# A change to a kernel

A Trainium2 kernel in raw Bass for eight cores. Each change is traced through the code before it is run; then its result is given, and at the end why.

## The inputs

From the reference program:

~~~python
kernel_name = 'mk_perceiver_d1_seqx_r2_bfb7d6'
~~~

The reference program's inputs, by name, type and shape, before any split over the cores:

~~~text
x: float32 [16, 64, 512]
ctx_768: float32 [16, 512, 384]
L0_xattn_Wq: float32 [512, 512]
L0_xattn_bq: float32 [512]
L0_xattn_Wk: float32 [384, 512]
L0_xattn_bk: float32 [512]
L0_xattn_Wv: float32 [384, 512]
L0_xattn_bv: float32 [512]
L0_xattn_Wo: float32 [512, 512]
L0_xattn_bo: float32 [512]
L0_attn_w_qkv: float32 [512, 3072]
L0_attn_w_out: float32 [1024, 512]
L0_attn_b_out: float32 [512]
L0_attn_ln_gamma: float32 [512]
L0_attn_ln_beta: float32 [512]
L0_ffn_W_fc: float32 [2048, 512]
L0_ffn_b_fc: float32 [2048]
L0_ffn_A_fc: float32 [16, 512]
L0_ffn_B_fc: float32 [2048, 16]
L0_ffn_W_proj: float32 [512, 2048]
L0_ffn_b_proj: float32 [512]
L0_ffn_A_proj: float32 [16, 2048]
L0_ffn_B_proj: float32 [512, 16]
~~~

## The kernel

This version passes the check below. Parts that the changes do not touch are left out, as marked.

~~~python
from contextlib import ExitStack
import numpy as np
import concourse.bass as bass
from concourse import mybir
from concourse.alu_op_type import AluOpType as ALU
ACT = mybir.ActivationFunctionType
F32 = mybir.dt.float32
F32R = mybir.dt.float32r
I32 = mybir.dt.int32
X, XY = mybir.AxisListType.X, mybir.AxisListType.XY
CORES = 8
P = 128
DMA = 16
BANK = 512
SBUF_FROM, SBUF_TO = 16512, 229144
B, Q, S, D, C = 2, 64, 512, 512, 384
TOK = B * Q
DC, CC, SC = D // P, C // P, S // P
# ... lines 19 to 21 left out
G = INNER // P
F = 2048
FT = F // P
R = 16
LR = 32
# ... lines 27 to 32 left out
VW = DH + 1
# ... lines 34 to 37 left out
LORA = 2.0
NORM_EPS = (1e-5, 1e-5, 1e-6, 1e-5)
PIECES = (4, 5, 0, 1, 2, 3)
class Arena:
    def __init__(self, nc, at, to):
        self.nc, self.at, self.to = nc, at, to
    def place(self, name, shape, dtype=F32):
        size = 4 * int(np.prod(shape[1:]))
        t = self.nc.alloc_sbuf_tensor_at(name, shape, dtype, offset=self.at)
        self.last = self.at
        self.at += -(-size // 32) * 32
        assert self.at <= self.to, (name, self.at, self.to)
        return t
    def over(self, name, shape, dtype):
        return self.nc.alloc_sbuf_tensor_at(name, shape, dtype, offset=self.last)
def perceiver(nc, a, out):
    with ExitStack() as st:
        def sem(name):
            return st.enter_context(nc.semaphore(name))
        pairs = [st.enter_context(nc.psum_tensor(f"banks{i}", [P, 2, BANK], F32)) for i in range(4)]
        keep = Arena(nc, SBUF_FROM, SBUF_TO)
        place = keep.place
        resid = place("resid", [P, D])
        ident = place("ident", [P, P])
        ones = place("ones", [P, P])
# ... lines 63 to 69 stand in the diff
        variance, power = place("variance", [P, 1]), place("power", [P, 1])
        stats, moments, rstd = place("stats", [P, 2, 6]), place("moments", [P, 2]), place("rstd", [P, 1])
        nansum = place("nansum", [P, NANS])
        isnan, anynan = place("isnan", [P, NANS]), place("anynan", [P, 1])
# ... lines 74 to 82 left out
        wmax, allmax, wscale, winv, wtwice = (place(n, [P, 2]) for n in ("wmax", "allmax", "wscale", "winv", "wtwice"))
        spread_max = place("spread_max", [P, P])
        hscale, unscale = place("hscale", [P, 1]), place("unscale", [P, LR])
        no_use = place("no_use", [P, 1])
        aT_raw = place("aT_raw", [P, DC + FT, R])
        mid_at = keep.at
# ... lines 89 to 96 stand in the diff
        xT_high, xT_low = act_of.place("xT_high", [P, DC, TOK], F32R), act_of.place("xT_low", [P, DC, TOK], F32R)
# ... lines 98 to 104 stand in the diff
        assert act_of.at <= first_pieces.at
        h_rows = first_pieces.place("h_rows", [P, F])
        bfc_raw = first_pieces.over("bfc_raw", [3 * LR, F], F32)
        b_fc = first_pieces.place("b_fc", [3 * LR, F], F32R)
        ffw_at = keep.at
        wfc_raw = place("wfc_raw", [P, DC, F])
        wfc = keep.over("wfc", [P, DC, F], F32R)
        wpj_raw = place("wpj_raw", [P, FT, D + 2 * R])
        wpj = keep.over("wpj", [P, FT, D + 2 * R], F32R)
        early = Arena(nc, ffw_at, keep.at)
# ... lines 115 to 124 left out
        work_at = keep.at
# ... lines 126 to 129 left out
        qT = cross.place("qT", [P, DC, TOK])
        at = cross.over("at", [P, DC, B, Q], F32)
# ... lines 132 to 135 left out
        latent = Arena(nc, work_at, work_to)
        wout = latent.place("wout", [P, G, D])
        qkT = latent.place("qkT", [P, 2 * G, TOK])
        lvals = [latent.place(f"lvals{b}", [P, LHEADS // 2, 2, DH]) for b in range(B)]
        lprobs = latent.place("lprobs", [P, G, 4, Q])
# ... lines 141 to 154 stand in the diff
        lora_loaded, bfc_loaded, bpj_loaded, stored = sem("lora_loaded"), sem("bfc_loaded"), sem("bpj_loaded"), sem("stored")
        ident_ready, ones_set, consts_set = sem("ident_ready"), sem("ones_set"), sem("consts_set")
        wk_high, wk_low, ctx_high, ctx_low, wv_high, wv_low = (sem(n) for n in ("wk_high", "wk_low", "ctx_high", "ctx_low", "wv_high", "wv_low"))
        mean_ready = sem("mean_ready")
        half_seen, moments_ready, eps_added, rstd_ready, xn_ready, xn_turned, xnT_ready = sem("half_seen"), sem("moments_ready"), sem("eps_added"), sem("rstd_ready"), sem("xn_ready"), sem("xn_turned"), sem("xnT_ready")
        q_ready, bq_scaled, q_biased, q_is_high, q_spread = sem("q_ready"), sem("bq_scaled"), sem("q_biased"), sem("q_is_high"), sem("q_spread")
        unit_ready, k_high, k_low, v_ready = sem("unit_ready"), sem("k_high"), sem("k_low"), sem("v_ready")
        scores_ready, rawmax_ready, max_ready, exp_done, clamped = (sem(n) for n in ("scores_ready", "rawmax_ready", "max_ready", "exp_done", "clamped"))
        turned, pv_ready, sum_inverted, out_taken = (sem(n) for n in ("turned", "pv_ready", "sum_inverted", "out_taken"))
# ... lines 164 to 174 stand in the diff
        a_high, a_low, bfc_high, bpj_high, bfc_low, bpj_low = (sem(n) for n in ("a_high", "a_low", "bfc_high", "bpj_high", "bfc_low", "bpj_low"))
        u_ready, u_step, u_packed, u_summed = (sem(n) for n in ("u_ready", "u_step", "u_packed", "u_summed"))
# ... lines 177 to 183 stand in the diff
        SEEN_BESIDE_BY_ACT = {1: (2,), 2: (3,), 3: (4,), 4: (5,), 6: (8,), 7: (9,), 8: (12,), 9: (13,)}
        SEEN_BESIDE_BY_DVE = {0: 0, 6: 6, 8: 10}
        WK_PARTS = slice(0, P), slice(P, 2 * P), slice(2 * P, D)
        def own(e):
            return slice(64 * e, 64 * e + 64)
        def unit_bank(w):
            return (U + S_ps)[w] if w < DC else U[w % 2]
# ... lines 191 to 206 left out
        def latent_values(k, b, e):
            to = lvals[b][64 * e:64 * e + 64, 8 * k:8 * k + 8, e, :]
            return to, S_ps[k][64 * b:64 * b + 64, :].rearrange("p (j e d) -> p j e d", j=8, e=2)[:, :, e, :]
        def all_maxima(w):
            return (S_ps[1], S_ps[0])[w][:, 0:P]
# ... lines 212 to 223 left out
        def _(sp):
            sp.dma_start(wk_raw[:, :, WK_PARTS[0]], a["wk"][:, :, WK_PARTS[0]]).then_inc(wk_loaded[0], DMA)
            for c in range(CC):
                sp.dma_start(ctx_raw[0][:, c, :], a["ctx"][:, 0, c, :]).then_inc(ctx0_loaded[c], DMA)
            for i in (1, 2):
                sp.dma_start(wk_raw[:, :, WK_PARTS[i]], a["wk"][:, :, WK_PARTS[i]]).then_inc(wk_loaded[i], DMA)
            sp.dma_start(resid[:], a["x"]).then_inc(x_loaded, DMA)
            sp.dma_start(col_biases[:], a["col_biases"]).then_inc(cols_loaded, DMA)
# ... lines 232 to 253 stand in the diff
                sp.dma_start(wfc_raw[:, i, :], a["wfc"][:, i, :]).then_inc(wfc_loaded[i], DMA)
            sp.wait_ge(scores_ready, B * PAIRS)
            sp.dma_start(wout[:], a["wout"]).then_inc(wout_loaded, DMA)
            sp.wait_ge(piece_ready, 2)
            sp.dma_start(bfc_raw[:], a["b_fc"]).then_inc(bfc_loaded, DMA)
            for i in range(4):
                sp.dma_start(wpj_raw[:, 4 * i:4 * i + 4, 0:D], a["wpj"][:, 4 * i:4 * i + 4, :]).then_inc(wpj_loaded[i], DMA)
            sp.wait_ge(piece_ready, 6)
            sp.dma_start(bpj_raw[:], a["b_pj"]).then_inc(bpj_loaded, DMA)
            for i in range(2):
                sp.wait_ge(o_ready, i + 1)
                cols = output_half(i)
                sp.dma_start(out[:, cols], o_rows[:, cols]).then_inc(stored, DMA)
            sp.wait_ge(stored, 2 * DMA)
        @block.gpsimd
        def _(pool):
            pool.memset(ident[:], 0.0).then_inc(ident_ready, 1)
            pool.wait_ge(ident_ready, 1)
            pool.affine_select(out=ident[:], in_=ident[:], compare_op=ALU.not_equal, fill=1.0, base=0,
# ... lines 273 to 277 left out
            for b in range(B):
                pool.memset(vals[b][:, :, :, DH:VW], 1.0).then_inc(consts_set, 1)
            pool.wait_ge(consts_set, 6)
            def invert_deviation(k):
# ... lines 282 to 296 stand in the diff
                pool.tensor_tensor(octet(o), octet(o), rowsum[o % 2][:].unsqueeze(3).to_broadcast((P, 4, 2, Q)), ALU.mult).then_inc(lnormed, 1)
            def fc_whole(i):
                pool.wait_ge(fc_rounded, 2 * i + 2)
                pool.tensor_scalar(wfc[:, i, :], wfc_raw[:, i, :], -MAGIC, 1.0, ALU.add, ALU.mult).then_inc(fc_ready, 1)
            lnormalise(0)
            lnormalise(1)
            fc_whole(0)
            lnormalise(2)
            lnormalise(3)
            fc_whole(1)
# ... lines 307 to 315 stand in the diff
        @block.scalar
        def _(act):
            def see_rest(i):
                k = seen(i)[1]
# ... lines 320 to 322 left out
            def unit(w):
# ... lines 324 to 328 left out
                else:
                    act.copy(vals[b][:, u, :, 0:DH], unit_bank(w)[:].rearrange("p (h d) -> p h d", h=HEADS)).then_inc(v_ready, 1)
            def take_norm(k):
                for half in range(2):
                    act.wait_ge(xn_turned, 2 * k + half + 1)
                    act.copy(xnT[:, 2 * half:2 * half + 2, :], turned_norm(half)).then_inc(xnT_ready, 1)
# ... lines 335 to 341 left out
            def high_keys_weights(part):
                act.wait_ge(wk_loaded[part], DMA)
                act.copy(wkh[:, :, WK_PARTS[part]], wk_raw[:, :, WK_PARTS[part]]).then_inc(wk_high, 1)
# ... lines 345 to 350 left out
            act.wait_ge(cols_loaded, DMA)
# ... lines 352 to 356 left out
            act.copy(wvh[:], wv_raw[:]).then_inc(wv_high, 1)
# ... lines 358 to 363 left out
            for r in range(4):
                act.copy(high_queries(r, r), queries(r)).then_inc(q_is_high, 1)
# ... lines 366 to 371 left out
            def copy_turned(n):
                act.wait_ge(turned, n + 1)
                act.wait_ge(pv_ready, n - 1)
                act.copy(probsT[n % 2][:], T_ps[n % 2][:]).then_inc(copied_by_act, 1)
            unit(5)
            for n in range(B * PAIRS):
                exponentials(n)
                if n > BY_SCALAR:
                    copy_turned(n - 1)
                for w in BESIDE.get(n, ()):
                    unit(w)
# ... lines 383 to 393 stand in the diff
                act.copy(qkT[:, 4 * i:4 * i + 4, :], by_chunk((S_ps + T_ps)[k][:])).then_inc(piece_copied, 1)
            def values(k):
                act.wait_ge(piece_ready, 5 + k)
                act.wait_ge(lvals_zeroed, B)
                for b, e in ((0, 0), (0, 1), (1, 0), (1, 1)):
                    to, bank = latent_values(k, b, e)
                    act.copy(to, bank).then_inc(lvals_ready, 1)
# ... lines 401 to 404 left out
            def copy_lturned(o):
                act.wait_ge(lturned, o + 1)
                act.copy(lprobsT[:, 4 * o:4 * o + 4, :], by_chunk(T_ps[o % 2][:])).then_inc(lturned_copied, 1)
            def take_louts(half):
                act.wait_ge(lpv_ready, half + 1)
                act.copy(louts[:, 4 * half:4 * half + 4, :], by_chunk(S_ps[half][:])).then_inc(louts_ready, 1)
            def fc_round(i, halves=(0, 1)):
                cols = slice(halves[0] * F // 2, (halves[-1] + 1) * F // 2)
                act.activation(wfc_raw[:, i, cols], wfc_raw[:, i, cols], ACT.Copy, scale=winv[:, 0:1], bias=MAGIC).then_inc(fc_rounded, len(halves))
# ... lines 414 to 433 left out
            act.copy(aT[:, :, 0:R], aT_raw[:, 0:DC]).then_inc(a_high, 1)
            act.copy(wpj[:, :, D:D + R], aT_raw[:, DC:]).then_inc(a_high, 1)
# ... lines 436 to 441 left out
            for half in range(2):
                act.copy(b_fc[:, half * F // 2:(half + 1) * F // 2], bfc_raw[:, half * F // 2:(half + 1) * F // 2]).then_inc(bfc_high, 1)
            act.wait_ge(bpj_loaded, DMA)
            act.copy(b_pj[:], bpj_raw[:]).then_inc(bpj_high, 1)
# ... lines 446 to 448 left out
            for half in range(2):
                act.wait_ge(xn_turned, 4 + half + 1)
                act.copy(xT_high[:, 2 * half:2 * half + 2, :], turned_norm(half)).then_inc(xT_is_high, 1)
# ... lines 452 to 454 left out
            def gelu(k):
                act.wait_ge(h_ready, k + 1)
                act.activation(h_rows[:, k * BANK:(k + 1) * BANK], (U + S_ps)[k][:], ACT.Gelu, scale=hscale[:]).then_inc(gelu_done, 1)
            def high(k):
                act.wait_ge(h_turned, k + 1)
                act.copy(h_high[:, 4 * k:4 * k + 4, :], by_chunk((T_ps + U)[k][:])).then_inc(h_is_high, 1)
# ... lines 461 to 470 left out
        def _(dve):
            def half_statistics(src, half):
                dve.bn_stats(stats[:, half, :], src).then_inc(half_seen, 1)
            def moments_of_halves(k):
# ... lines 475 to 477 left out
                dve.tensor_scalar(variance[:], moments[:, 1:2], NORM_EPS[k], None, ALU.add).then_inc(eps_added, 1)
            def statistics(k):
# ... lines 480 to 482 left out
                dve.wait_ge(rstd_ready, k + 1)
            def normalise():
                for half in range(2):
                    cols = slice(half * D // 2, (half + 1) * D // 2)
                    dve.tensor_scalar(xn[:, cols], resid[:, cols], moments[:, 0:1], rstd[:], ALU.subtract, ALU.mult).then_inc(xn_ready, 1)
            def low(dst, raw, high, done):
                dve.tensor_tensor(dst, raw, high.bitcast(F32), ALU.subtract).then_inc(done, 1)
# ... lines 490 to 496 left out
            def see_rest(i):
# ... lines 498 to 502 left out
                dve.scalar_tensor_tensor(first[:], first[:], 0.0, second[:], ALU.mult, ALU.mult, accum_out=nansum[:, at_k:at_k + 1]).then_inc(seen_by_dve, 1)
            dve.memset(ones[:], 1.0).then_inc(ones_set, 1)
# ... lines 505 to 516 left out
            dve.wait_ge(cols_loaded, DMA)
            dve.tensor_scalar(bqs[:], bq, SCALE, None, ALU.mult).then_inc(bq_scaled, 1)
# ... lines 519 to 529 left out
            def maximum(n):
                dve.wait_ge(scores_ready, n + 1)
                dve.tensor_reduce(rawmax[n % 2][:], S_ps[n % 2][:], X, ALU.max, negate=True).then_inc(rawmax_ready, 1)
# ... lines 533 to 544 left out
            def take_outputs(g):
# ... lines 546 to 550 left out
                for e in range(2):
                    rows = slice(64 * e, 64 * e + 64)
                    dst = outs[rows, b, half * P:(half + 1) * P].rearrange("p (h e) -> p h e", h=4)
                    dve.tensor_tensor(dst, o[rows, :, e, 0:DH], rsum[rows].unsqueeze(2).to_broadcast((64, 4, DH)), ALU.mult).then_inc(out_taken, 1)
            def bias_outputs(g):
# ... lines 556 to 558 left out
                dve.tensor_tensor(at[:, chunks, b, :], U[b][:, half * P:(half + 1) * P].rearrange("p (k q) -> p k q", k=2),
                                  bv[:, chunks].unsqueeze(2).to_broadcast((P, 2, Q)), ALU.add).then_inc(at_biased, 1)
            def choose(chunks, batches):
                shape = (P, chunks.stop - chunks.start, batches.stop - batches.start, Q)
                dve.copy_predicated(at[:, chunks, batches], T_ps[0][:, 0:1].bitcast(I32).unsqueeze(1).unsqueeze(2).to_broadcast(shape),
                                    uniform[:, chunks, batches].unsqueeze(3).to_broadcast(shape)).then_inc(at_ready, 1)
            N = B * PAIRS
            maximum(0)
            for n in range(N):
# ... lines 568 to 574 left out
                if n == 0:
                    dve.wait_ge(ctx_high, 2 * CC)
                    low(ctl[1][:], ctx_raw[1][:], cth[1][:], ctx_low)
                    dve.tensor_scalar(ctxmean[:], ctxsum[:], 1.0 / S, None, ALU.mult).then_inc(mean_ready, 1)
# ... lines 579 to 582 left out
                if n == 12:
                    dve.wait_ge(uniform_summed, 1)
                    dve.tensor_copy(uniform_rows[:], U[0][0:B, :]).then_inc(uniform_copied, 1)
                if n == 14:
# ... lines 587 to 589 left out
                    dve.tensor_tensor(uniform[:], U[0][:, DC * Q:DC * Q + DC * B].rearrange("p (k b) -> p k b", k=DC), bv.unsqueeze(2).to_broadcast((P, DC, B)), ALU.add).then_inc(uniform_ready, 1)
# ... lines 591 to 595 left out
            dve.tensor_reduce(anynan[:], isnan[:], X, ALU.max).then_inc(nan_step, 1)
# ... lines 597 to 599 left out
            dve.wait_ge(at_biased, 3)
            choose(slice(0, 2), slice(0, 2))
            choose(slice(2, 4), slice(0, 1))
            take_outputs(3)
# ... lines 604 to 610 stand in the diff
                dve.tensor_tensor(resid[:, cols], y_banks[half][:, 0:D // 2], resid[:, cols], ALU.add).then_inc(x_ready, 1)
                dve.wait_ge(x_ready, half + 1)
                half_statistics(resid[:, cols], half)
# ... lines 614 to 621 stand in the diff
                dve.tensor_reduce(rowmax[o % 2][:], s, X, ALU.max).then_inc(lmax_ready, 1)
                dve.wait_ge(lmax_ready, o + 1)
                dve.tensor_tensor(octet(o).rearrange("p g r k -> p r g k"), s, rowmax[o % 2][:].unsqueeze(3).to_broadcast((P, 2, 4, Q)), ALU.subtract).then_inc(shifted, 1)
            def lsum(o):
# ... lines 626 to 628 left out
                dve.tensor_reduce(rowsum[o % 2][:], octet(o), X, ALU.add).then_inc(lsum_ready, 1)
                dve.wait_ge(lsum_ready, o + 1)
                dve.reciprocal(rowsum[o % 2][:], rowsum[o % 2][:]).then_inc(lsum_inverted, 1)
            def part_max(w, i, raw, loaded, axes=X):
# ... lines 633 to 644 left out
            def whole_max(w):
                dve.wait_ge(part_seen, 4 * w + 4)
                dve.tensor_reduce(wmax[:, w:w + 1], absmax[:, w, :], X, ALU.max).then_inc(wmax_ready, 1)
                dve.wait_ge(wmax_ready, w + 1)
                dve.tensor_scalar(spread_max[:], ident[:], wmax[:, w:w + 1], None, ALU.mult).then_inc(max_spread, 1)
            def scales(w):
                dve.wait_ge(allmax_turned, w + 1)
                dve.tensor_reduce(allmax[:, w:w + 1], all_maxima(w), X, ALU.max).then_inc(allmax_ready, 1)
                dve.wait_ge(allmax_ready, w + 1)
                dve.tensor_scalar(wscale[:, w:w + 1], allmax[:, w:w + 1], 1.0 / QMAX, None, ALU.mult).then_inc(scale_step, 1)
# ... lines 655 to 657 left out
                dve.tensor_scalar(wtwice[:, w:w + 1], winv[:, w:w + 1], LORA, None, ALU.mult).then_inc(scale_step, 1)
            def low_rows(k):
                dve.wait_ge(bfc_high, k + 1)
                rows, cols = slice(2 * LR, 3 * LR), slice(k * F // 2, (k + 1) * F // 2)
                low(b_fc[rows, cols], bfc_raw[rows, cols], b_fc[rows, cols], bfc_low)
# ... lines 663 to 677 left out
            low(aT[:, :, R:2 * R], aT_raw[:, 0:DC], aT[:, :, 0:R], a_low)
            low(wpj[:, :, D + R:D + 2 * R], aT_raw[:, DC:], wpj[:, :, D:D + R], a_low)
            pj_part(3)
            whole_max(1)
            scales(1)
            for half in range(2):
# ... lines 684 to 690 stand in the diff
            dve.wait_ge(y2_step, 2)
            dve.wait_ge(rstd_ready, 3)
            dve.wait_ge(beta_added, 1)
            dve.scalar_tensor_tensor(resid[:], y_rows[:], rstd[:], resid[:], ALU.mult, ALU.add).then_inc(x_ready, 1)
            dve.wait_ge(x_ready, 3)
            for half in range(2):
                half_statistics(resid[:, half * D // 2:(half + 1) * D // 2], half)
            moments_of_halves(3)
            for half in range(2):
                cols = slice(half * D // 2, (half + 1) * D // 2)
                dve.tensor_scalar(xn[:, cols], resid[:, cols], moments[:, 0:1], None, ALU.subtract).then_inc(xn_ready, 1)
            fc_last_whole()
            for half in range(2):
                dve.wait_ge(xT_is_high, half + 1)
                low(xT_low[:, 2 * half:2 * half + 2, :], turned_norm(half), xT_high[:, 2 * half:2 * half + 2, :], xT_is_low)
# ... lines 706 to 715 stand in the diff
                dve.wait_ge(u_step, 3 * w + 3)
                low(u[LR:2 * LR, :], u_raw[:], u[0:LR, :], u_packed)
# ... lines 718 to 724 stand in the diff
            pj_whole(2)
            for k in range(4):
                if k == 1:
                    pj_whole(3)
                dve.wait_ge(h_is_high, k + 1)
# ... lines 730 to 740 stand in the diff
                dve.wait_ge(z_ready, i + 1)
                dve.scalar_tensor_tensor(o_rows[:, cols], (S_ps[1], O_ps[1])[i][:, 0:D // 2], wscale[:, 1:2], (o_rows, resid)[i][:, cols], ALU.mult, ALU.add).then_inc(o_ready, 1)
        @block.tensor
        def _(pe):
            def unit(w):
# ... lines 746 to 748 left out
                cols = slice(u * P, (u + 1) * P)
                if kind == "keys":
                    ops = [(l[:, c, cols], r[:, c, :]) for c in range(CC) for l, r in ((wkh, cth[b]), (wkl, cth[b]), (wkh, ctl[b]))]
                else:
                    ops = [(l[:, c, cols], r[:, c, :]) for c in range(CC) for l, r in ((cth[b], wvh), (cth[b], wvl), (ctl[b], wvh))]
# ... lines 754 to 759 left out
                for k, (l, r) in enumerate(ops):
                    if w == 0 and k % 3 == 0:
                        pe.wait_ge(ctx_low, k // 3 + 1)
                    mm = pe.matmul(unit_bank(w)[:], l, r, start=(k == 0), stop=(k == len(ops) - 1))
                mm.then_inc(unit_ready, 1)
            def turn_norm(k):
                for half in range(2):
                    pe.wait_ge(xn_ready, 2 * k + half + 1)
                    for c in range(2):
                        at_c = (2 * half + c) * P
                        mm = pe.transpose(norm_banks[half][:, c * P:(c + 1) * P], xn[:, at_c:at_c + P], ident[:])
                    mm.then_inc(xn_turned, 1)
            def keep_warm(times, bank=S_ps[1]):
                for _ in range(times):
                    pe.matmul(bank[:, 0:P], ones[:], ones[:], start=True, stop=True)
# ... lines 775 to 783 left out
            for m in range(DC):
                for c in range(DC):
                    mm = pe.matmul(T_ps[0][:, m * P:(m + 1) * P], wq[:, c, m * P:(m + 1) * P], xnT[:, c, :], start=(c == 0), stop=(c == DC - 1))
            mm.then_inc(q_ready, 1)
            unit(3)
            unit(4)
            def scores(n):
# ... lines 791 to 798 left out
                pe.matmul(S_ps[n % 2][:], q_low[:, j, b, :], keys[b][:, j, :], start=False, stop=True).then_inc(scores_ready, 1)
            def turn_probs(n):
# ... lines 801 to 803 left out
                for c in range(SC):
                    mm = pe.transpose(T_ps[n % 2][:, c * P:(c + 1) * P], probs[n % 2][:, c * P:(c + 1) * P], ident[:])
                mm.then_inc(turned, 1)
            def weighted_values(n):
# ... lines 808 to 812 left out
                for c in range(SC):
                    pair = vals[b][:, c].rearrange("p (g e j) d -> p g j e d", g=2, e=2)[:, j // 4, j % 4]
                    mm = pe.matmul(O_ps[g % 2][:, (j % 4) * 2 * VW:(j % 4 + 1) * 2 * VW], probsT[n % 2][:, c * P:(c + 1) * P], pair,
                                   start=(c == 0), stop=(c == SC - 1))
                mm.then_inc(pv_ready, 1)
            def turn_outputs(g):
                b, half = g // 2, g % 2
                pe.wait_ge(out_taken, 2 * (g + 1))
                pe.transpose(U[b][:, half * P:(half + 1) * P], outs[:, b, half * P:(half + 1) * P], ident[:]).then_inc(outs_turned, 1)
            def uniform_values(c):
                pe.wait_ge(mean_ready, 1)
                pe.wait_ge(*used_up(len(UNITS) - 2))
                mm = pe.matmul(U[0][0:B, :], ctxmean[:, c, :], wv_raw[:, c, :], start=(c == 0), stop=(c == CC - 1))
                if c == CC - 1:
                    mm.then_inc(uniform_summed, 1)
            def turn_uniform():
                pe.wait_ge(uniform_copied, 1)
                for k in range(DC):
                    mm = pe.transpose(U[0][:, DC * Q + k * B:DC * Q + (k + 1) * B], uniform_rows[:, k * P:(k + 1) * P], ident[0:B, 0:B])
# ... lines 832 to 838 stand in the diff
            scores(0)
            unit(5)
            for n in range(N):
                if n + 1 < N:
# ... lines 843 to 845 left out
                if n >= 13:
                    pe.wait_ge(*used_up(len(UNITS) - 1))
                    keep_warm(2, U[1])
# ... lines 849 to 857 left out
                    turn_outputs(1)
            turn_probs(N - 1)
            weighted_values(N - 2)
            turn_outputs(2)
# ... lines 862 to 867 stand in the diff
            turn_outputs(3)
            project_attention(1, range(0, 2))
# ... lines 870 to 876 stand in the diff
                pe.wait_ge(wqkv_loaded[PIECES[k]], DMA)
                for m in range(4):
                    for c in range(DC):
                        if k == 0 and m == 0 and c % 2 == 0:
                            pe.wait_ge(xnT_ready, 2 + c // 2 + 1)
                        mm = pe.matmul((S_ps + T_ps)[k][:, m * P:(m + 1) * P], wqkv[:, PIECES[k], c, m * P:(m + 1) * P], xnT[:, c, :], start=(c == 0), stop=(c == DC - 1))
                    if m == 3:
                        mm.then_inc(piece_ready, 1)
            def values(k, beside=None):
                pe.wait_ge(wqkv_loaded[PIECES[4 + k]], DMA)
                pe.wait_ge(piece_copied, k + 1)
                for c in range(DC):
                    mm = pe.matmul(S_ps[k][:], xnT[:, c, :], wqkv[:, PIECES[4 + k], c, :], start=(c == 0), stop=(c == DC - 1))
                    if c == DC - 1:
                        mm.then_inc(piece_ready, 1)
                    if beside is not None and c == 1:
# ... lines 893 to 898 stand in the diff
                for pair in range(2):
                    for g in range(4 * half, 4 * half + 4):
                        for i in range(2):
                            rows = slice(32 * (2 * pair + i), 32 * (2 * pair + i) + 32)
                            for b in range(B):
                                toks = slice(b * Q, (b + 1) * Q)
                                mm = pe.matmul(lscore_banks[pair][64 * b:64 * b + 64, i, g * Q:(g + 1) * Q], qkT[rows, g, toks], qkT[rows, G + g, toks], start=True, stop=True)
                    mm.then_inc(lscores_ready, 1)
            def turn_maxima(w):
                pe.wait_ge(max_spread, w + 1)
                pe.matmul(all_maxima(w), ones[:], spread_max[:], start=True, stop=True).then_inc(allmax_turned, 1)
            def turn_lprobs(o):
# ... lines 911 to 913 left out
                for i in range(4):
                    mm = pe.transpose(T_ps[o % 2][:, i * P:(i + 1) * P], octet(o)[:, i].rearrange("p r k -> p (r k)"), ident[:])
                mm.then_inc(lturned, 1)
            def lweighted(k):
                pe.wait_ge(lturned_copied, 2 * k + 2)
                pe.wait_ge(lvals_ready, 4 * k + 4)
                for i in range(4):
                    for b in range(B):
                        for o in (2 * k, 2 * k + 1):
                            pair = (4 * (4 * k + i) + 2 * (o % 2)) // 2
                            dst = S_ps[k][64 * (o % 2):64 * (o % 2) + 64, i * TOK + b * Q:i * TOK + (b + 1) * Q]
                            mm = pe.matmul(dst, lvals[b][:, pair].rearrange("p e d -> p (e d)"), lprobsT[:, 4 * o + i, b * Q:(b + 1) * Q], start=True, stop=True)
                mm.then_inc(lpv_ready, 1)
            def project_latents(chunks, halves=(0, 1)):
                for half in halves:
                    cols = slice(half * D // 2, (half + 1) * D // 2)
# ... lines 930 to 941 stand in the diff
                            turn_maxima(1)
                        mm = pe.matmul(y2_banks[half][:, 0:D // 2], louts[:, g, :], wout[:, g, cols], start=False, stop=(g == G - 1))
                        if g == G - 1:
                            mm.then_inc(y2_ready, 1)
# ... lines 946 to 962 left out
            keep_warm(17)
# ... lines 964 to 977 left out
            def add_lora(k):
# ... lines 979 to 981 left out
                pe.matmul((U + S_ps)[k][:], u_fc[:], b_fc[:, k * BANK:(k + 1) * BANK], start=False, stop=True).then_inc(h_ready, 1)
            def turn_hidden(k):
                pe.wait_ge(gelu_done, k + 1)
                for i in range(4):
                    f = 4 * k + i
                    mm = pe.transpose((T_ps + U)[k][:, i * P:(i + 1) * P], h_rows[:, f * P:(f + 1) * P], ident[:])
                mm.then_inc(h_turned, 1)
            def project(k, half, chunks=range(4)):
                cols = slice(D // 2, D + 2 * R) if half == 0 else slice(0, D // 2)
                pe.wait_ge(pj_ready, k + 1)
                pe.wait_ge(h_is_low, k + 1)
                for f in (4 * k + i for i in chunks):
                    for n, part in enumerate((h_high, h_low)):
                        mm = pe.matmul(O_ps[half][:, 0:cols.stop - cols.start], part[:, f, :], wpj[:, f, cols], start=(f == 0 and n == 0), stop=(half == 0 and f == FT - 1 and n == 1))
                if half == 0 and f == FT - 1:
                    mm.then_inc(u_summed, 1)
            def output_lora(half):
                bank = (S_ps[1], O_ps[1])[half]
                pe.matmul(bank[:, 0:D // 2], u_pj[:], b_pj[:, output_half(half)], start=(half == 0), stop=True).then_inc(z_ready, 1)
            hidden(0)
            pe.wait_ge(unscale_ready, 1)
            pe.transpose(T_ps[1][0:LR, 0:TOK], unscale[:], ident[:]).then_inc(unscale_turned, 1)
            pe.wait_ge(a_low, 2)
            parts = [(aT[:, c, 0:R], x[:, c, :]) for x in (xT_high, xT_low) for c in range(DC)] + [(aT[:, c, R:2 * R], xT_high[:, c, :]) for c in range(DC)]
            for n, (low_rank, x) in enumerate(parts):
                mm = pe.matmul(O_ps[0][0:R, 0:TOK], low_rank, x, start=(n == 0), stop=(n == len(parts) - 1))
            mm.then_inc(u_ready, 1)
# ... lines 1009 to 1019 left out
            project(1, 0)
            turn_hidden(3)
            project(2, 0)
            project(0, 1)
# ... lines 1024 to 1030 stand in the diff
            pe.wait_ge(bpj_low, 1)
            output_lora(0)
            project(3, 1, range(2, 4))
# ... lines 1034 to 1040 stand in the diff
def chunks(w):
    return np.ascontiguousarray(w.reshape(-1, P, w.shape[1]).transpose(1, 0, 2))
def by_pair_group(v):
    return v.reshape(2, 4, 2, DH, *v.shape[1:]).swapaxes(1, 2).reshape(v.shape)
def pieces(w):
    blocks = w.reshape(DC, P, 6, BANK).transpose(1, 2, 0, 3)
    placed = np.empty_like(blocks)
    placed[:, list(PIECES)] = blocks[:, [0, 2, 1, 3, 4, 5]]
    return np.ascontiguousarray(placed)
def three_times(rows):
    padded = np.zeros((3, LR, rows.shape[1]), rows.dtype)
    padded[:, :len(rows)] = rows
    return padded.reshape(3 * LR, -1)
def columns(v):
    return v.reshape(DC, P).T
def kernel(x, ctx_768, L0_xattn_Wq, L0_xattn_bq, L0_xattn_Wk, L0_xattn_bk, L0_xattn_Wv, L0_xattn_bv, L0_xattn_Wo, L0_xattn_bo,
           L0_attn_w_qkv, L0_attn_w_out, L0_attn_b_out, L0_attn_ln_gamma, L0_attn_ln_beta, L0_ffn_W_fc, L0_ffn_b_fc, L0_ffn_A_fc,
           L0_ffn_B_fc, L0_ffn_W_proj, L0_ffn_b_proj, L0_ffn_A_proj, L0_ffn_B_proj):
    import concourse.bacc as bacc
    from concourse.bass_utils import run_bass_kernel_spmd
    x, ctx = np.asarray(x), np.asarray(ctx_768)
    every = {
        "wk": chunks(np.asarray(L0_xattn_Wk)), "wv": chunks(by_pair_group(np.asarray(L0_xattn_Wv).T).T), "wq": chunks(np.asarray(L0_xattn_Wq)),
# ... lines 1064 to 1076 stand in the diff
        own = slice(core * B, (core + 1) * B)
        others = [b for b in range(CORES * B) if b // B != core]
        maps.append({
            **every,
            "x": np.ascontiguousarray(x[own].reshape(P, D)),
            "ctx": np.ascontiguousarray(ctx[own].reshape(B, S, CC, P).transpose(3, 0, 2, 1)),
            "rest": np.concatenate([ctx[others].reshape(P, -1), x[others].reshape(P, -1)], axis=1),
# ... lines 1084 to 1089 left out
    return np.concatenate([r.results[core]["out_dram"].reshape(B, Q, D) for core in range(CORES)])
~~~

## The check

Each version is built for the chip and then run in the instruction-level simulator with its race detector on. The run must end, and the outputs must be finite and agree with the reference within bounds. A version can fail by a data race, a semaphore race, a deadlock, NaN or inf, wrong values, a read of memory that it has not written, or a refusal by the build. The simulator fills memory that was never written with NaN and refuses most reads of bytes that still belong to an earlier tile.

## Change 1, to the kernel above

~~~diff
--- before.py
+++ after.py
@@ -63,7 +63,8 @@
         xn = place("xn", [P, D])
         outs = keep.over("outs", [P, B, D // 2], F32)
         xnT = place("xnT", [P, DC, TOK])
-        bo_rows = place("bo_rows", [P, D])
+        row_biases = place("row_biases", [P, D])
+        bout_row, bo_row, gamma_row, beta_row = (row_biases[LR * i:LR * i + 1, :] for i in range(4))
         col_biases = place("col_biases", [P, 3, DC])
         bq, bk, bv = (col_biases[:, i, :] for i in range(3))
         bqs = place("bqs", [P, DC])
@@ -89,8 +90,7 @@
         wq, wo, wqkv = place("wq", [P, DC, D]), place("wo", [P, DC, D]), place("wqkv", [P, 6, DC, BANK])
         mid_to = keep.at
         rows_of = Arena(nc, mid_at, mid_at + 8 * 1024)
-        gamma_rows, beta_rows, bproj_rows = (rows_of.place(f"{n}_rows", [P, D]) for n in ("gamma", "beta", "b_proj"))
-        bout_row = rows_of.place("bout_row", [1, D])
+        gamma_rows, beta_rows = (rows_of.place(f"{n}_rows", [P, D]) for n in ("gamma", "beta"))
         ring = Arena(nc, mid_at + 16 * 1024, mid_to)
         rest = [ring.place(f"rest{i}", [P, REST]) for i in range(RING)]
         act_of = Arena(nc, rows_of.at, mid_to)
@@ -98,7 +98,7 @@
         h_high, h_low = act_of.place("h_high", [P, FT, TOK], F32R), act_of.place("h_low", [P, FT, TOK], F32R)
         aT, b_pj = act_of.place("aT", [P, DC, 2 * R], F32R), act_of.place("b_pj", [3 * LR, D], F32R)
         u_fc, u_pj = act_of.place("u_fc", [3 * LR, TOK], F32R), act_of.place("u_pj", [3 * LR, TOK], F32R)
-        u_raw, u_rows = act_of.place("u_raw", [LR, TOK]), act_of.place("u_rows", [P, R])
+        u_raw, u_rows = act_of.place("u_raw", [LR, TOK]), act_of.place("u_rows", [P, LR])
         o_rows = act_of.place("o_rows", [P, D])
         bpj_raw = act_of.over("bpj_raw", [3 * LR, D], F32)
         first_pieces = Arena(nc, mid_to - 16 * 1024, mid_to)
@@ -141,14 +141,13 @@
         lprobsT = latent.place("lprobsT", [P, LHEADS // 2, TOK])
         louts = latent.place("louts", [P, G, TOK])
         y_rows = latent.place("y_rows", [P, D])
-        bout_high, bout_low, ones_row = latent.place("bout_high", [1, D], F32R), latent.place("bout_low", [1, D], F32R), latent.place("ones_row", [1, P], F32R)
         U, S_ps, T_ps, O_ps = ([pair[:, i, :] for i in range(2)] for pair in pairs)
         lscore_banks = (pairs[0], pairs[3])
         norm_banks = (O_ps[1], T_ps[0])
         y_banks, y2_banks = (O_ps[0], T_ps[1]), (U[0], U[1])
         wk_loaded, ctx0_loaded = [sem(f"wk_loaded{i}") for i in range(3)], [sem(f"ctx0_loaded{c}") for c in range(CC)]
         ctx1_loaded, wv_loaded, x_loaded, wq_loaded, wo_loaded = (sem(n) for n in ("ctx1_loaded", "wv_loaded", "x_loaded", "wq_loaded", "wo_loaded"))
-        cols_loaded, bo_loaded, rows_loaded = sem("cols_loaded"), sem("bo_loaded"), sem("rows_loaded")
+        cols_loaded, rows_loaded, rows_copied = sem("cols_loaded"), sem("rows_loaded"), sem("rows_copied")
         rest_loaded, seen_by_act, seen_by_dve = [sem(f"rest_loaded{i}") for i in range(RING)], sem("seen_by_act"), sem("seen_by_dve")
         wqkv_loaded, wout_loaded = [sem(f"wqkv_loaded{i}") for i in range(6)], sem("wout_loaded")
         wfc_loaded, wpj_loaded = [sem(f"wfc_loaded{i}") for i in range(4)], [sem(f"wpj_loaded{i}") for i in range(4)]
@@ -164,11 +163,11 @@
         copied_by_dve, copied_by_act = sem("copied_by_dve"), sem("copied_by_act")
         nan_step, nan_summed = sem("nan_step"), sem("nan_summed")
         uniform_summed, uniform_copied, uniform_turned, uniform_ready, outs_turned, at_biased, at_ready = (sem(n) for n in ("uniform_summed", "uniform_copied", "uniform_turned", "uniform_ready", "outs_turned", "at_biased", "at_ready"))
-        y_ready, x_biased, x_ready, beta_added = sem("y_ready"), sem("x_biased"), sem("x_ready"), sem("beta_added")
+        y_ready, x_ready, beta_added, rows_spread = sem("y_ready"), sem("x_ready"), sem("beta_added"), sem("rows_spread")
         piece_ready, piece_copied, lvals_zeroed, lvals_ready = (sem(n) for n in ("piece_ready", "piece_copied", "lvals_zeroed", "lvals_ready"))
         lscores_ready, lmax_ready, shifted, lexp_done = (sem(n) for n in ("lscores_ready", "lmax_ready", "shifted", "lexp_done"))
         lsum_ready, lsum_inverted, lnormed, lturned, lturned_copied, lpv_ready, louts_ready = (sem(n) for n in ("lsum_ready", "lsum_inverted", "lnormed", "lturned", "lturned_copied", "lpv_ready", "louts_ready"))
-        bout_split, y2_ready, y2_step = sem("bout_split"), sem("y2_ready"), sem("y2_step")
+        y2_ready, y2_step = sem("y2_ready"), sem("y2_step")
         part_seen, wmax_ready, max_spread, allmax_turned, allmax_ready, scale_step = (sem(n) for n in ("part_seen", "wmax_ready", "max_spread", "allmax_turned", "allmax_ready", "scale_step"))
         fc_rounded, fc_ready, pj_ready = sem("fc_rounded"), sem("fc_ready"), sem("pj_ready")
         fc_last_ready, pj_rounded = sem("fc_last_ready"), sem("pj_rounded")
@@ -177,7 +176,7 @@
         xT_is_high, xT_is_low = sem("xT_is_high"), sem("xT_is_low")
         h_ready, gelu_done, h_turned, h_is_high, h_is_low = (sem(n) for n in ("h_ready", "gelu_done", "h_turned", "h_is_high", "h_is_low"))
         hscale_ready, unscale_ready, unscale_turned = sem("hscale_ready"), sem("unscale_ready"), sem("unscale_turned")
-        half_out, z_ready, o_ready = sem("half_out"), sem("z_ready"), sem("o_ready")
+        halves_set, half_out, z_ready, o_ready = sem("halves_set"), sem("half_out"), sem("z_ready"), sem("o_ready")
         block = st.enter_context(nc.Block())
         UNITS = [(kind, b, u) for b in range(B) for kind in ("keys", "values") for u in range(DC)]
         BESIDE = {0: [6], 1: [7], **{n: [n + 6] for n in range(2, 10)}}
@@ -232,22 +231,19 @@
             sp.dma_start(wv_raw[:], a["wv"]).then_inc(wv_loaded, DMA)
             sp.dma_start(wq[:], a["wq"]).then_inc(wq_loaded, DMA)
             sp.dma_start(ctx_raw[1][:], a["ctx"][:, 1]).then_inc(ctx1_loaded, DMA)
+            sp.dma_start(row_biases[0:P:LR, :], a["rows"]).then_inc(rows_loaded, DMA)
             for i in range(RESTS):
                 if i >= RING:
                     sp.wait_ge(*seen(i - RING))
                 sp.dma_start(rest[(i + 2) % RING][:], a["rest"][:, i * REST:(i + 1) * REST]).then_inc(rest_loaded[(i + 2) % RING], DMA)
                 if i == 8:
                     sp.dma_start(wo[:], a["wo"]).then_inc(wo_loaded, DMA)
-                    sp.dma_start(bo_rows[:], a["bo"].partition_broadcast(P)).then_inc(bo_loaded, DMA)
             for piece, last in zip(PIECES, (9, 9, 11, 12, 13, 13)):
                 sp.wait_ge(*seen(last))
                 if last > 10:
                     sp.wait_ge(*seen(11))
                 sp.dma_start(wqkv[:, piece], a["wqkv"][:, piece]).then_inc(wqkv_loaded[piece], DMA)
             sp.wait_ge(q_ready, 1)
-            sp.dma_start(bout_row[:], a["b_out"].unsqueeze(0)).then_inc(rows_loaded, DMA)
-            for n, t in (("gamma", gamma_rows), ("beta", beta_rows), ("b_proj", bproj_rows)):
-                sp.dma_start(t[:], a[n].partition_broadcast(P)).then_inc(rows_loaded, DMA)
             sp.dma_start(aT_raw[:], a["aT"]).then_inc(lora_loaded, DMA)
             sp.wait_ge(unit_ready, len(UNITS))
             for i in range(4):
@@ -282,15 +278,12 @@
                 pool.wait_ge(eps_added, k + 1)
                 pool.tensor_tensor(rstd[:], variance[:], power[:], ALU.pow).then_inc(rstd_ready, 1)
             invert_deviation(0)
-            pool.wait_ge(bo_loaded, DMA)
-            pool.wait_ge(xn_ready, 2)
-            pool.tensor_tensor(resid[:], resid[:], bo_rows[:], ALU.add).then_inc(x_biased, 1)
             invert_deviation(1)
             pool.wait_ge(xn_ready, 4)
             pool.wait_ge(pv_ready, B * PAIRS)
             for b in range(B):
                 pool.memset(lvals[b][:], 0.0).then_inc(lvals_zeroed, 1)
-            pool.wait_ge(rows_loaded, 4 * DMA)
+            pool.wait_ge(rows_copied, 2)
             pool.tensor_tensor(resid[:], resid[:], beta_rows[:], ALU.add).then_inc(beta_added, 1)
             def lnormalise(o):
                 pool.wait_ge(lsum_inverted, o + 1)
@@ -307,9 +300,7 @@
             fc_whole(2)
             invert_deviation(2)
             invert_deviation(3)
-            pool.wait_ge(xn_ready, 6)
-            pool.tensor_tensor(resid[:], resid[:], bproj_rows[:], ALU.add).then_inc(beta_added, 1)
-            pool.wait_ge(beta_added, 2)
+            pool.wait_ge(rstd_ready, 4)
             pool.wait_ge(bpj_high, 1)
             rows = slice(2 * LR, 3 * LR)
             pool.tensor_tensor(b_pj[rows], bpj_raw[rows], b_pj[rows].bitcast(F32), ALU.subtract).then_inc(bpj_low, 1)
@@ -383,11 +374,11 @@
                 for i in SEEN_BESIDE_BY_ACT.get(n, ()):
                     see_rest(i)
             copy_turned(B * PAIRS - 1)
-            act.wait_ge(rows_loaded, 4 * DMA)
-            act.wait_ge(y_ready, 2)
-            act.copy(ones_row[:], ones[0:1, :]).then_inc(bout_split, 1)
-            act.copy(bout_high[:], bout_row[:]).then_inc(bout_split, 1)
+            act.wait_ge(rows_spread, 1)
+            act.copy(gamma_rows[:], U[0][:]).then_inc(rows_copied, 1)
             take_norm(1)
+            act.wait_ge(rows_spread, 2)
+            act.copy(beta_rows[:], U[1][:]).then_inc(rows_copied, 1)
             def piece(k):
                 act.wait_ge(piece_ready, k + 1)
                 i = (0, 2, 1, 3)[k]
@@ -604,7 +595,6 @@
             bias_outputs(3)
             dve.wait_ge(at_biased, 4)
             choose(slice(2, 4), slice(1, 2))
-            dve.wait_ge(x_biased, 1)
             for half in range(2):
                 cols = slice(half * D // 2, (half + 1) * D // 2)
                 dve.wait_ge(y_ready, half + 1)
@@ -614,8 +604,6 @@
             moments_of_halves(1)
             dve.wait_ge(rstd_ready, 2)
             normalise()
-            dve.wait_ge(bout_split, 2)
-            low(bout_low[:], bout_row[:], bout_high[:], bout_split)
             def lmaximum(o):
                 dve.wait_ge(lscores_ready, o + 1)
                 s = lscore_banks[o % 2].rearrange("p r (g k) -> p r g k", g=G)[:, :, 4 * (o // 2):4 * (o // 2) + 4, :]
@@ -684,7 +672,7 @@
                 dve.wait_ge(y2_ready, half + 1)
                 half_statistics(y2_banks[half][:, 0:D // 2], half)
             moments_of_halves(2)
-            dve.wait_ge(rows_loaded, 4 * DMA)
+            dve.wait_ge(rows_copied, 1)
             for half in range(2):
                 cols = slice(half * D // 2, (half + 1) * D // 2)
                 dve.scalar_tensor_tensor(y_rows[:, cols], y2_banks[half][:, 0:D // 2], moments[:, 0:1], gamma_rows[:, cols], ALU.subtract, ALU.mult).then_inc(y2_step, 1)
@@ -706,10 +694,10 @@
             dve.wait_ge(rstd_ready, 4)
             dve.tensor_scalar(hscale[:], rstd[:], wscale[:, 0:1], None, ALU.mult).then_inc(hscale_ready, 1)
             dve.tensor_scalar(unscale[:], variance[:].to_broadcast((P, LR)), rstd[:], winv[:, 0:1], ALU.mult, ALU.mult).then_inc(unscale_ready, 1)
-            def pack(w, u, bank):
+            def pack(w, u, bank, rows):
                 dve.wait_ge(u_ready, w + 1)
                 dve.wait_ge(u_step, 3 * w + 1)
-                dve.tensor_scalar(u_raw[0:R, :], bank[0:R, 0:TOK], wtwice[0:R, w:w + 1], None, ALU.mult).then_inc(u_step, 1)
+                dve.tensor_scalar(u_raw[0:rows, :], bank[0:rows, 0:TOK], wtwice[0:rows, w:w + 1], None, ALU.mult).then_inc(u_step, 1)
                 dve.wait_ge(u_step, 3 * w + 2)
                 dve.tensor_copy(u[0:LR, :], u_raw[:]).then_inc(u_step, 1)
                 dve.tensor_copy(u[2 * LR:3 * LR, :], u_raw[:]).then_inc(u_packed, 1)
@@ -718,7 +706,8 @@
             low_rows(0)
             dve.wait_ge(unscale_turned, 1)
             dve.tensor_copy(u_raw[:], T_ps[1][0:LR, 0:TOK]).then_inc(u_step, 1)
-            pack(0, u_fc, O_ps[0])
+            dve.memset(u_rows[:, R:LR], 1.0 / LORA).then_inc(halves_set, 1)
+            pack(0, u_fc, O_ps[0], R)
             low_rows(1)
             pj_whole(0)
             pj_whole(1)
@@ -730,11 +719,10 @@
                 low(h_low[:, 4 * k:4 * k + 4, :], by_chunk((T_ps + U)[k][:]), h_high[:, 4 * k:4 * k + 4, :], h_is_low)
             dve.wait_ge(u_summed, 1)
             dve.wait_ge(u_packed, 2)
-            dve.tensor_reduce(u_rows[:], O_ps[0][:, D // 2:D // 2 + 2 * R].rearrange("p (i r) -> p r i", i=2), X, ALU.add).then_inc(u_step, 1)
-            dve.wait_ge(beta_added, 2)
+            dve.tensor_reduce(u_rows[:, 0:R], O_ps[0][:, D // 2:D // 2 + 2 * R].rearrange("p (i r) -> p r i", i=2), X, ALU.add).then_inc(u_step, 1)
             dve.wait_ge(bpj_low, 1)
             dve.scalar_tensor_tensor(o_rows[:, output_half(0)], O_ps[0][:, 0:D // 2], wscale[:, 1:2], resid[:, output_half(0)], ALU.mult, ALU.add).then_inc(half_out, 1)
-            pack(1, u_pj, S_ps[0])
+            pack(1, u_pj, S_ps[0], LR)
             dve.wait_ge(half_out, 1)
             for i in range(2):
                 cols = output_half(i)
@@ -832,7 +820,7 @@
                 mm.then_inc(uniform_turned, 1)
             def project_attention(half, chunks):
                 for k in chunks:
-                    mm = pe.matmul(y_banks[half][:, 0:D // 2], at[:, k].rearrange("p b q -> p (b q)"), wo[:, k, half * D // 2:(half + 1) * D // 2], start=(k == 0), stop=(k == DC - 1))
+                    mm = pe.matmul(y_banks[half][:, 0:D // 2], at[:, k].rearrange("p b q -> p (b q)"), wo[:, k, half * D // 2:(half + 1) * D // 2], start=False, stop=(k == DC - 1))
                     if k == DC - 1:
                         mm.then_inc(y_ready, 1)
             N = B * PAIRS
@@ -862,6 +850,9 @@
             pe.wait_ge(nan_step, 2)
             pe.matmul(T_ps[0][:, 0:1], ones[:], anynan[:], start=True, stop=True).then_inc(nan_summed, 1)
             weighted_values(N - 1)
+            pe.wait_ge(rows_loaded, DMA)
+            for half in range(2):
+                pe.matmul(y_banks[half][:, 0:D // 2], ones[LR:LR + 1, :], bo_row[:, half * D // 2:(half + 1) * D // 2], start=True, stop=False)
             pe.wait_ge(wo_loaded, DMA)
             pe.wait_ge(at_ready, 2)
             project_attention(0, range(0, 2))
@@ -870,7 +861,9 @@
             pe.wait_ge(at_ready, 3)
             project_attention(0, range(2, 4))
             project_attention(1, range(2, 4))
-            keep_warm(12)
+            for i, row in enumerate((gamma_row, beta_row)):
+                pe.matmul(U[i][:], ones[LR * (2 + i):LR * (2 + i) + 1, :], row, start=True, stop=True).then_inc(rows_spread, 1)
+            keep_warm(4)
             turn_norm(1)
             keep_warm(2)
             def piece(k):
@@ -893,6 +886,8 @@
                         lscores(beside)
             def lscores(half):
                 pe.wait_ge(piece_copied, 2 * half + 2)
+                if not half:
+                    pe.wait_ge(rows_copied, 2)
                 if half:
                     pe.wait_ge(shifted, 2)
                     pe.wait_ge(allmax_ready, 1)
@@ -930,12 +925,10 @@
                     for g in chunks:
                         if g == 0:
                             pe.wait_ge(shifted, 4)
-                            pe.wait_ge(bout_split, 3)
-                            pe.matmul(y2_banks[half][:, 0:D // 2], ones_row[:], bout_high[:, cols], start=True, stop=False)
-                            pe.matmul(y2_banks[half][:, 0:D // 2], ones_row[:], bout_low[:, cols], start=False, stop=False)
+                            pe.matmul(y2_banks[half][:, 0:D // 2], ones[0:1, :], bout_row[:, cols], start=True, stop=False)
                             pe.wait_ge(wout_loaded, DMA)
                             if half == 0:
-                                keep_warm(5, O_ps[0])
+                                keep_warm(4, O_ps[0])
                         if g % 4 == 0:
                             pe.wait_ge(louts_ready, g // 4 + 1)
                         if half == 1 and g == G - 2:
@@ -1024,7 +1017,8 @@
             project(3, 0)
             project(1, 1)
             pe.wait_ge(u_step, 4)
-            pe.transpose(S_ps[0][0:R, 0:TOK], u_rows[:], ident[:]).then_inc(u_ready, 1)
+            pe.wait_ge(halves_set, 1)
+            pe.transpose(S_ps[0][0:LR, 0:TOK], u_rows[:], ident[:]).then_inc(u_ready, 1)
             project(2, 1)
             project(3, 1, range(2))
             pe.wait_ge(u_packed, 4)
@@ -1034,7 +1028,7 @@
             output_lora(1)
 SHAPES = {
     "x": (P, D), "ctx": (P, B, CC, S), "rest": (P, RESTS * REST), "wk": (P, CC, D), "wv": (P, CC, D), "wq": (P, DC, D), "wo": (P, DC, D),
-    "col_biases": (P, 3, DC), "bo": (D,), "b_out": (D,), "gamma": (D,), "beta": (D,), "b_proj": (D,),
+    "col_biases": (P, 3, DC), "rows": (4, D),
     "wqkv": (P, 6, DC, BANK), "wout": (P, G, D), "wfc": (P, DC, F), "wpj": (P, FT, D),
     "aT": (P, DC + FT, R), "b_fc": (3 * LR, F), "b_pj": (3 * LR, D),
 }
@@ -1064,13 +1058,12 @@
         "wo": chunks(by_pair_group(np.asarray(L0_xattn_Wo))),
         "col_biases": np.ascontiguousarray(np.stack([columns(np.asarray(L0_xattn_bq)), columns(np.asarray(L0_xattn_bk)),
                                                      columns(by_pair_group(np.asarray(L0_xattn_bv)))], axis=1)),
-        "bo": np.asarray(L0_xattn_bo), "b_out": np.asarray(L0_attn_b_out), "gamma": np.asarray(L0_attn_ln_gamma),
-        "beta": np.asarray(L0_attn_ln_beta), "b_proj": np.asarray(L0_ffn_b_proj),
+        "rows": np.stack([np.asarray(v) for v in (L0_attn_b_out, L0_xattn_bo, L0_attn_ln_gamma, L0_attn_ln_beta)]),
         "wqkv": pieces(np.asarray(L0_attn_w_qkv)),
         "wout": chunks(np.asarray(L0_attn_w_out)), "wfc": chunks(np.asarray(L0_ffn_W_fc).T), "wpj": chunks(np.asarray(L0_ffn_W_proj).T),
         "aT": np.concatenate([chunks(np.asarray(L0_ffn_A_fc).T), chunks(np.asarray(L0_ffn_A_proj).T)], axis=1),
         "b_fc": three_times(np.concatenate([np.asarray(L0_ffn_B_fc).T, np.asarray(L0_ffn_b_fc)[None]])),
-        "b_pj": three_times(np.asarray(L0_ffn_B_proj).T),
+        "b_pj": three_times(np.concatenate([np.asarray(L0_ffn_B_proj).T, np.asarray(L0_ffn_b_proj)[None]])),
     }
     maps = []
     for core in range(CORES):
~~~

### Trace

1. The diff, hunk by hunk.
- `bo_rows` becomes `row_biases` [P, D], with one-row views at partitions 0, 32, 64, 96.
- `rows_of` shrinks to two rows, 4 KiB, so `act_of` starts 4 KiB lower; `u_rows` grows to [P, 32].
- `bout_high`, `bout_low`, `ones_row`, `bo_loaded`, `x_biased` and `bout_split` go; `rows_copied`, `rows_spread` and `halves_set` come.
- SP: one `rows` DMA replaces five.
- Pool: the bo and b_proj additions go; beta waits on `rows_copied`.
- ACT: copies U[0] to `gamma_rows` and U[1] to `beta_rows`.
- DVE: waits change; `pack` takes a row count; `u_rows[:, R:LR]` is set to 0.5.
- PE: K=1 matmuls for bo, gamma, beta, b_out; attention uses `start=False`; a 32-row transpose of `u_rows`.
- Host: `rows` (4, D); `b_pj` gets b_proj as row 16.

2. Load. `row_biases[0:P:LR, :]` names partitions 0, 32, 64, 96, four rows of 512, matching `(4, D)`. The partition step is in dim 0. A four-row DMA uses fewer engines, but its semaphore still reaches 16 only when all landed, as the Trainium skill's DMA page states. `pe.wait_ge(rows_loaded, DMA)` is met by that DMA alone. The buffer is overlaid by nothing printed, and its unwritten partitions are not read by any printed line.

3. Operand legality of the K=1 matmuls. `ones[LR:LR + 1, :]` with `bo_row` start at 32; gamma at 64 with `LR * (2 + 0)`; beta at 96; b_out at 0. Both operands of each start at the same partition, all multiples of 32. Contraction is 1, M=128, N=256 or 512, so each output fits one bank. The fp32 row-tiled form is already used by `lscores` up to partition 96. `ones` is 1.0 on all partitions.

4. Could two row tiles write one bank at once? bo writes O_ps[0] and T_ps[1], both from row tile 32; gamma writes U[0] and beta U[1], different banks. The next writer of the y and y2 banks uses all 128 rows, and so cannot run beside a row tile that occupies part of the array. No bank has two disjoint row tiles.

5. Are O_ps[0] and T_ps[1] free when bo is written, earlier than the old first write? N is 16. O_ps[0] last held group 2. `turn_outputs(2)` precedes on PE and waits `out_taken` at `2 * (2 + 1)` = 6, two per group, so group 2 has been read. T_ps[1] last held turned probabilities 15, which ACT copies into `probsT[1]`; `weighted_values(15)` reads that copy just before bo. Its waits are left out (808 to 812), but they are unchanged and must cover that copy for its own operand. Both banks are free.

6. Accumulation. bo is `start=True` on columns 0:256 with M=128, clearing bits in all quadrants of the bank. The following chunks 0, 1, then 2, 3 are `start=False` on the same columns. In between, `turn_outputs(3)` writes U[1], so no start touches the y banks. The sum is bo plus attention; `y_ready` still comes at k=3. DVE adds the unaltered x in `resid`, so dropping the Pool addition loses nothing.

7. Is U free for gamma and beta? PE has waited `at_ready` 3. The third `choose` follows `dve.wait_ge(at_biased, 4)`, so every `bias_outputs` read of U is complete; the uniform read of U[0] at n=14 is earlier on the same FIFO engine. The next writers are `lscores(0)`, into pairs[0], which is U. It waits `rows_copied` 2, and ACT increments that after both reads. Closed.

8. Counts and cycles. ACT: gamma waits `rows_spread` 1, then `take_norm(1)`, then beta. PE issues both row matmuls before `turn_norm(1)`, with no wait on ACT between. `turn_norm(1)` needs `xn_ready` 4, from DVE, which needs `rstd_ready` 2, from Pool's `invert_deviation(1)`; that stands before Pool's `rows_copied` wait. `lvals_zeroed` also comes before it. No cycle. Only ACT increments `rows_copied`, in order, so 1 means gamma and 2 means beta.

9. `resid` ordering. Pool's beta addition waits `xn_ready` 4, so DVE has finished reading `resid` for `normalise()` of norm 1. DVE's later update waits `beta_added` 1. The second `beta_added` increment is gone and so are its printed waiters, on Pool and DVE. The removed `xn_ready` 2 wait also kept Pool from overwriting `rstd`; now `eps_added` 2 does, since DVE issues it after the first normalise.

10. The shifted arena, in KiB from mid_at. wq 0–8, wo 8–16, pieces 0 to 5 of wqkv from 16, 8 each, end 64. gamma 0–2, beta 2–4, xT_high 4–6, xT_low 6–8, h_high 8–16, h_low 16–24, aT 24–24.5, b_pj 24.5–26.5, u_fc, u_pj, u_raw to 28, u_rows 128 bytes, o_rows to just over 30. The assert against 48 holds.

11. Do those overlays meet live readers? wq's last reads precede `rows_spread` on PE. wo is read before `y_ready`; h_high is much later. o_rows/bpj_raw now lies in piece 1 instead of piece 2; its DMA waits `piece_ready` 6, and piece 1 is read at k=3, count 4. aT is written by ACT after `values` waited for 5 and 6. The older `rest` data under these bytes was replaced by the wqkv DMAs, which PE waited for. No live overlap.

12. b_out. `ones[0:1, :]` times `bout_row` starts y2 in U[half] after `shifted` 4, so the lscores have been read; `gamma_rows` was copied long before. PE saw `rows_loaded` earlier. The split copies are not needed in fp32.

13. b_proj through LoRA. `u_rows[:, 16:32]` is 0.5; after the transpose, rows 16–31 of S_ps[0] are 0.5. `pack(1, …, LR)` multiplies by `wtwice` = 2·winv, giving winv in row 16. `b_pj` row 16 is b_proj, rows 17–31 are zero padding. `output_lora` runs for both halves, and DVE multiplies by `wscale`: b_proj once in each half. Would stale row 16 from `u_fc` survive? No: all 32 rows of `u_raw` are rewritten. `pack(0, …, R)` keeps the unscale row for b_fc.

14. Its semaphores. `u_step`: 1 copy, 2 and 3 in pack 0, 4 the reduce; PE waits 4 and `halves_set` 1, so all 32 columns are written. `u_raw` is rewritten after `u_packed` 2. o_rows over `bpj_raw` still waits `bpj_low` 1, and Pool's read waits `bpj_high` 1.

15. Weighing. Nothing found fails. The riskiest access is the early bo write into T_ps[1] and O_ps[0], closed by `turn_outputs(2)`'s `out_taken` wait and by the copy that `weighted_values(15)` consumes; the only residue is its unprinted wait. The forecast is a pass.

Verdict before the run: it passes the check (chance of passing: 88 in 100).

### Result

The version passed the check. It also gave the right result on a Trainium2 chip.

## Why change 1 passed

A near version failed with a data race:

~~~text
RaceCondition: Serialization hazard (Pool instruction with Q7 core 4 reading SBUF partitions 64-79 then Pool instruction with Q7 core 0 reading SBUF partitions 64-79): the earlier instruction is Pool instruction #27 and engine Pool is only synchronized with Pool instructions through #26 when the current instruction issues; two Q7 cores both reading, or both writing, the same 16 SBUF partitions at the same time can corrupt data and hang the Pool engine (seen on trn2 hardware). Make the Pool engine wait for the earlier instruction's completion before it issues the current one.
Earlier instruction:
[cut]
~~~

From that version to this one:

~~~diff
--- before.py
+++ after.py
@@ -301,4 +301,5 @@
             invert_deviation(2)
             invert_deviation(3)
+            pool.wait_ge(rstd_ready, 4)
             pool.wait_ge(bpj_high, 1)
             rows = slice(2 * LR, 3 * LR)
~~~

The easiest break is on Pool, where the change removes the b_proj addition and `pool.wait_ge(beta_added, 2)`. That wait had also held the `b_pj` subtraction until earlier Pool work was complete.

What remains in front of the subtraction is `invert_deviation(3)`, whose `ALU.pow` runs over [P, 1] operands starting at partition 0, so core 4 reads partitions 64–79. The subtraction uses `rows = slice(2 * LR, 3 * LR)`, starting at 64. Cores are counted from the operand's start partition, so core 0 reads those same partitions. `bpj_high` comes from ACT and says nothing of the pow.

`pool.wait_ge(rstd_ready, 4)` closes this: each `invert_deviation` adds 1, so 4 means the fourth pow is complete. The near version lacks exactly this line, and its message reports Pool synchronized only through #26, with #27 as the earlier reader. The later instruction is cut off, but the subtraction is the only Pool instruction after the added wait. DVE waits `rstd_ready` 3 before the `eps_added` increment that `invert_deviation(3)` awaits, so the fourth pow is the only earlier Pool instruction not yet known to be complete. The rule that two cores may not read the same 16 partitions at once comes from the message; the Trainium skill adds that consecutive Pool instructions are no barrier between cores.

The new PSUM uses are also ordered: `rows_copied` 2 precedes `lscores(0)`, and `shifted` 4 precedes b_out.

The trace in hindsight. The pass was reached without its deciding reason. Step 9 noted the removed `beta_added` waiters but checked only `resid` and `rstd`; no step asked what `pool.wait_ge(rstd_ready, 4)` is for, or examined the Pool cores.

Step 4 is false: "The next writer of the y and y2 banks uses all 128 rows" and "No bank has two disjoint row tiles". After gamma (row 64, U[0]) and beta (row 96, U[1]), `lscores(0)` writes pairs[0] from 32-row slices at 0 and 32. Step 7's `rows_copied` 2 orders them, as the `piece_copied` 2 wait before it in `lscores(0)` already does.

Step 5 rested on left-out waits in `weighted_values`; the result bears it out for this schedule and check.

To carry over. When a Pool instruction and its completion wait are removed, check whether that wait also separated two remaining Pool instructions whose operands start at different partitions but overlap, and whether another completion wait now does so.
